# A change to a kernel

A Trainium2 kernel in raw Bass. Each change is traced through the code before it is run; then its result is given, and at the end why.

## The inputs

The reference program's inputs, by name, type and shape:

~~~text
x: float32 [12500, 64]
src: int32 [412500]
dst: int32 [412500]
edge_weight1: float32 [412500, 1]
L0_gnn_W1: float32 [64, 64]
L0_gnn_b1: float32 [64]
L0_gnn_W2: float32 [64, 64]
L0_gnn_b2: float32 [64]
L1_gnn_eW1: float32 [129, 128]
L1_gnn_eb1: float32 [128]
L1_gnn_eW2: float32 [128, 128]
L1_gnn_eb2: float32 [128]
L1_gnn_nW1: float32 [192, 128]
L1_gnn_nb1: float32 [128]
L1_gnn_nW2: float32 [128, 64]
L1_gnn_nb2: float32 [64]
~~~

## The kernel

This version passes the check below. Parts that the changes do not touch are left out, as marked.

~~~python
import concourse.bass as bass
from concourse import mybir
from contextlib import ExitStack
N_NODES = 12500
N_EDGES = 412500
P = 128
NB = 100
ROWS = NB * P
TI = 3224
LAST = N_EDGES - 127 * TI
PAD = 98 * P
GRP = 4
# ... lines 13 to 19 left out
NT = 3328
BODY = 32
HT = 16
TURNS = NT // BODY
NC = NT // P
F = 64
HID = 128
def gnn_kernel(nc, x, src, dst, ew, W1, b1, W2, b2, eW1, eb1, eW2, eb2, nW1, nb1, nW2, nb2, out):
    fp32 = mybir.dt.float32
    bf16 = mybir.dt.bfloat16
    i32 = mybir.dt.int32
    ALU = mybir.AluOpType
    ACT = mybir.ActivationFunctionType
    AX = mybir.AxisListType.X
    DS = bass.ds
    root = ExitStack()
    with root:
        def sem(name):
            return root.enter_context(nc.semaphore(name))
        s_mark = sem("s_mark")
# ... lines 40 to 42 left out
        def sbt(ctx, name, shape, dt):
            return ctx.enter_context(nc.sbuf_tensor(name, shape, dt))
        def pst(ctx, name, dt=fp32):
            return ctx.enter_context(nc.psum_tensor(name, [P, 512 if dt == fp32 else 1024], dt))
        def dram(name, shape, dt):
            return nc.dram_tensor(name, shape, dt).ap()
        recs = {"d": dram("rec_d", (P * NT, 4), i32), "s": dram("rec_s", (P * NT, 4), i32)}
        tofs = {"d": dram("tof_d", (TURNS * 2, HT), i32), "s": dram("tof_s", (TURNS * 2, HT), i32)}
        recT = dram("rec_t", (NT, 2 * P), i32)
        SD = dram("pairs", (1, 2 * EP + 2 * P), i32)
        e0d = dram("e0d", (1, NT), i32)
        tab_h = dram("tab_h", (ROWS, F), fp32)
        tab_e = dram("tab_e", (ROWS, F), fp32)
        tab_q = dram("tab_q", (ROWS, HID), fp32)
        X = sbt(root, "X", [P, NB, F], fp32)
        ACC = sbt(root, "ACC", [P, NB * (2 * F + 1)], fp32)
        acc64 = ACC[:, 0:NB * F].rearrange("p (b f) -> p b f", f=F)
        acc65 = ACC[:, 0:NB * (F + 1)].rearrange("p (b f) -> p b f", f=F + 1)
# ... lines 61 to 66 stand in the diff
        s_ld, s_fill, s_c, s_pc = sem("s_ld"), sem("s_fill"), sem("s_c"), sem("s_pc")
        s_k, s_km = sem("s_k"), sem("s_km")
        st = ExitStack()
        with st:
            E = {"s": sbt(st, "E_s", [P, TI + 1], i32), "d": sbt(st, "E_d", [P, TI + 1], i32)}
            Wt = sbt(st, "Wt", [P, TI], fp32)
            HI = {k: sbt(st, f"HI_{k}", [P, TI], bf16) for k in "sd"}
            LO = {k: sbt(st, f"LO_{k}", [P, TI], bf16) for k in "sd"}
            pair = ACC[:, 0:2 * TI].bitcast(i32).rearrange("p (t c) -> p t c", c=2)
            itmp = ACC[:, 2 * TI:3 * TI].bitcast(i32)
            junkb = ACC[:, 3 * TI:3 * TI + TI // 2].bitcast(bf16)
            tail = sbt(st, "tail", [1, 2 * P], i32)
            U = sbt(st, "U", [P, P], bf16)
            ones = sbt(st, "ones", [P, P], bf16)
            onef = sbt(st, "onef", [P, P], fp32)
            fill = sbt(st, "fill", [P, 416, 4], i32)
            oh = [sbt(st, f"oh{n}", [P, GRP, P], bf16) for n in range(2)]
# ... lines 84 to 86 left out
            posi = sbt(st, "posi", [P, HALF_T], i32)
            sloti = sbt(st, "sloti", [P, HALF_T], i32)
            idx = [sbt(st, f"idx{n}", [P, HALF_T], i32) for n in range(2)]
            rec = [sbt(st, f"rec{n}", [P, HALF_T, 4], i32) for n in range(2)]
            scr = [sbt(st, f"scr{n}", [1, 16], i32) for n in range(2)]
            run = {k: sbt(st, f"run_{k}", [P, P], fp32) for k in "sd"}
            cum = {k: sbt(st, f"cum_{k}", [P, NB], fp32) for k in "sd"}
# ... lines 94 to 96 left out
            c99 = {n: sbt(st, f"c99_{n}", [P, ND], fp32) for n in ("cnt", "nt", "tb", "st", "base", "delta", "z")}
            c99i = sbt(st, "c99i", [P, ND], i32)
            bad = sbt(st, "bad", [P, 1], fp32)
            badi = sbt(st, "badi", [P, 1], i32)
            rows = {n: sbt(st, f"rows_{n}", [NC, P], i32) for n in ("s", "d", "e")}
            e0s = [sbt(st, f"e0s{n}", [1, NT], i32) for n in range(2)]
            with nc.Block() as block:
                @block.sync
                def _(e):
# ... lines 106 to 112 left out
                    e.dma_start(X[:, 0:97, :], x[0:97 * P, :].rearrange("(b p) f -> p b f", p=P)).then_inc(s_ld, 16)
                    e.dma_start(X[0:N_NODES - 97 * P, 97, :], x[97 * P:N_NODES, :]).then_inc(s_ld, 16)
                    e.wait_ge(s_fill, 3)
# ... lines 116 to 119 left out
                    e.dma_start(SD[0:1, 0:2 * EP].rearrange("a (p t) -> (a p) t", p=P), ACC[:, 0:2 * TI].bitcast(i32)).then_inc(s_pc, 16)
# ... lines 121 to 124 left out
                def _(e):
# ... lines 126 to 128 left out
                    e.memset(X[:, :, :], 0.0).then_inc(s_c, 1)
# ... lines 130 to 147 left out
                        n += 4
                @block.gpsimd
                def _(e):
                    e.iota(iota[:, :], pattern=[[1, P]], base=0, channel_multiplier=0,
                           allow_small_or_imprecise_dtypes=True).then_inc(s_fill, 1)
                    e.iota(Tt[:, :], pattern=[[P, NC]], base=0, channel_multiplier=1, allow_small_or_imprecise_dtypes=True)
                    e.memset(fill[:, :, 1:4], 0).then_inc(s_fill, 1)
                    e.wait_ge(s_fill, 2)
                    e.memset(fill[:, :, 0:1], PAD)
                    e.memset(fill[:, :, 1:2].bitcast(fp32), -1.0).then_inc(s_fill, 1)
                    e.wait_ge(s_fill, 3)
                    e.tensor_copy(iotb[:, :], iota[:, :]).then_inc(s_fill, 1)
                    e.memset(ones[:, :], 1.0).then_inc(s_fill, 1)
                    e.memset(onef[:, :], 1.0)
                    e.memset(idn[:, :], 0.0).then_inc(s_fill, 1)
                    e.memset(U[:, :], 1.0).then_inc(s_fill, 1)
                    e.wait_ge(s_fill, 7)
# ... lines 165 to 171 stand in the diff
                pk = pst(kx, "pk")
                pr = pst(kx, "pr")
                kn = [1]
                with nc.Block() as block:
                    @block.vector
                    def _(e):
                        def link(ins):
                            kn[0] += 1
                            ins.then_inc(s_k, 1)
                            e.wait_ge(s_k, kn[0])
                        def clear(k):
                            e.memset(cum[k][:, 0:1], float(TI))
                            link(e.memset(cum[k][:, ND:NB], 0.0))
                        for k in "sd":
                            clear(k)
                        link(e.tensor_tensor(itmp, E["d"][:, 1:TI + 1], E["d"][:, 0:TI], ALU.is_lt))
                        link(e.tensor_reduce(bad[:, :], itmp, AX, ALU.max))
                        for k in "sd":
                            for b in range(1, ND):
                                link(e.tensor_scalar(junkb, HI[k][:, :], float(b), 0.0, ALU.is_ge, ALU.add, accum_out=cum[k][:, b:b + 1]))
                        e.sem_inc(s_km, 1)
                        e.wait_ge(s_km, 2)
                        for k in "ds":
                            tot = pk[:, 0:NB] if k == "d" else pk[:, 128:128 + NB]
                            c = c99
                            link(e.tensor_copy(cum[k][:, :], tot))
                            link(e.tensor_tensor(c["cnt"][:, :], cum[k][:, 0:ND], cum[k][:, 1:NB], ALU.subtract))
                            link(e.tensor_scalar(c["cnt"][:, :], c["cnt"][:, :], 127.0, None, ALU.add))
# ... lines 200 to 202 left out
                            link(e.tensor_tensor_scan(c["tb"][:, :], c["nt"][:, :], c["z"][:, :], 0.0, ALU.add, ALU.add))
                            link(e.tensor_tensor(c["tb"][:, :], c["tb"][:, :], c["nt"][:, :], ALU.subtract))
                            link(e.memset(run[k][:, :], 0.0))
                            link(e.tensor_scalar(run[k][:, 0:ND], c["tb"][:, :], 128.0, None, ALU.mult))
                            link(e.tensor_tensor(ge[:, :, :], Tt[:, :].unsqueeze(2).to_broadcast([P, NC, ND]),
                                                 c["tb"][:, :].unsqueeze(1).to_broadcast([P, NC, ND]), ALU.is_ge))
                            link(e.tensor_reduce(bT[k][:, :], ge[:, :, :], AX, ALU.add))
                            link(e.tensor_scalar(bT[k][:, :], bT[k][:, :], -1.0, None, ALU.add))
                            if k == "d":
                                link(e.scalar_tensor_tensor(c["st"][:, :], cum[k][:, 0:ND], -1.0,
                                                            cum[k][:, 0:1].to_broadcast([P, ND]), ALU.mult, ALU.add))
# ... lines 214 to 216 left out
                                link(e.tensor_tensor(gd[:, :, :], ge[:, :, :], c["delta"][:, :].unsqueeze(1).to_broadcast([P, NC, ND]),
                                                     ALU.mult))
                                link(e.tensor_reduce(e0[:, :], gd[:, :, :], AX, ALU.add))
                                link(e.scalar_tensor_tensor(e0[:, :], Tt[:, :], 128.0, e0[:, :], ALU.mult, ALU.add))
# ... lines 221 to 224 left out
                        for n, k in enumerate("sde"):
                            link(e.tensor_copy(rows[k][:, :], pr[0:NC, n * P:(n + 1) * P]))
                    @block.tensor
                    def _(e):
                        e.wait_ge(s_km, 1)
                        e.matmul(pk[:, 0:NB], lhsT=onef[:, :], rhs=cum["d"][:, :], start=True, stop=True)
                        e.matmul(pk[:, 256:257], lhsT=onef[:, :], rhs=bad[:, :], start=True, stop=True)
                        e.matmul(pk[:, 128:128 + NB], lhsT=onef[:, :], rhs=cum["s"][:, :], start=True, stop=True).then_inc(s_km, 1)
                        e.wait_ge(s_km, 3)
                        e.transpose(pr[0:NC, 0:P], bT["s"][:, :], idn[:, :])
                        e.transpose(pr[0:NC, P:2 * P], bT["d"][:, :], idn[:, :])
                        e.transpose(pr[0:NC, 2 * P:3 * P], e0[:, :], idn[:, :]).then_inc(s_km, 1)
                z0 = sem("z0")
                with nc.Block() as block:
                    @block.sync
                    def _(e):
                        for k in "sd":
                            e.dma_start(tofs[k].rearrange("(c a) t -> c (a t)", c=NC), rows[k][:, :]).then_inc(z0, 16)
# ... lines 243 to 251 left out
            def sort(key, other, guard=None, beside=None):
# ... lines 253 to 260 left out
                q_oh, q_r, q_v, q_i = sem(f"q_oh{key}"), sem(f"q_r{key}"), sem(f"q_v{key}"), sem(f"q_i{key}")
                q_s = [sem(f"q_s{key}{n}") for n in range(2)]
                NV = SB_GROUPS * 6 + 2 * 7
                px = ExitStack()
                with px:
                    R = [pst(px, f"R{key}{n}") for n in range(2)]
                    T = [pst(px, f"T{key}{n}") for n in range(2)]
                    rn = run[key]
                    with nc.Block() as block:
                        @block.vector
                        @guarded
                        def _(e):
                            e.sem_inc(q_v, 1)
                            with e.Fori(0, S_TURNS) as i:
                                n = 0
                                def did(ins):
                                    nonlocal n
                                    ins.then_inc(q_v, 1)
# ... lines 279 to 282 left out
                                for g in range(SB_GROUPS):
                                    need(n)
                                    if g == 0:
                                        e.wait_ge(q_r, i * SB_GROUPS + 1)
                                        onehots(e, oh[0], HI[key], i, 0).then_inc(q_oh, 1)
                                    if g + 1 < SB_GROUPS:
                                        e.wait_ge(q_r, i * SB_GROUPS + (g + 1))
                                        onehots(e, oh[(g + 1) % 2], HI[key], i, g + 1).then_inc(q_oh, 1)
# ... lines 291 to 320 left out
                        def _(e):
                            e.sem_inc(q_r, 1)
                            with e.Fori(0, S_TURNS) as i:
                                for g in range(SB_GROUPS):
# ... lines 325 to 333 left out
                                    for k in range(GRP):
                                        last = e.matmul(T[b][:, 0:P], lhsT=ones[:, :], rhs=oh[b][:, k, :], start=k == 0, stop=k == GRP - 1)
                                    last.then_inc(q_r, 1)
# ... lines 337 to 351 left out
            z1 = [sem(f"z1{h}") for h in range(2)]
            def runs(block):
                def half(e, h):
                    regs = [e.alloc_register(f"rr{h}_{n}") for n in range(HT)]
                    with e.Fori(0, TURNS) as i:
                        e.load(regs, e0s[h][0:1, DS(i * BODY + h * HT, HT)])
                        for t in range(HT):
                            o = e.snap(regs[t], min_val=0, max_val=EP)
                            e.dma_start(recT[DS(i * BODY + (h * HT + t), 1), :], SD[0:1, DS(o * 2, 2 * P)]).then_inc(z1[h], 16)
# ... lines 361 to 365 left out
            with tx:
# ... lines 367 to 371 left out
                t_l, t_f, t_p, t_r, t_s = sem("t_l0"), sem("t_f"), sem("t_p"), sem("t_r"), [sem("t_s0"), sem("t_s1")]
                t_l = [t_l, sem("t_l1")]
                rv = recs["d"].rearrange("(s t) c -> s t c", s=P)
                with nc.Block() as block:
                    @block.sync
                    def _(e):
                        for c in range(NC + 1):
# ... lines 379 to 382 left out
                            if c >= 1:
                                q = c - 1
                                e.wait_ge(t_r, 2 * q + 4)
                                e.dma_start(rv[:, q * P:(q + 1) * P, :], RD[q % 2][:, :, :]).then_inc(t_s[q % 2], 16)
# ... lines 387 to 389 left out
                    def _(e):
# ... lines 391 to 393 left out
                        e.tensor_scalar(b128[:, :], bT["d"][:, :], 128.0, None, ALU.mult).then_inc(t_f, 1)
# ... lines 395 to 410 left out
                    def _(e):
                        for c in range(NC):
# ... lines 413 to 416 left out
                            e.transpose(pq[c % 2][:, P:2 * P], TF[c % 2][:, 1, :], idn[:, :]).then_inc(t_p, 1)
            z2 = sem("z2")
# ... lines 419 to 432 left out
        nW = {}
# ... lines 434 to 447 left out
        s_n = sem("s_n")
        s_na = sem("s_na")
        s_w = sem("s_w")
        s_h0 = sem("s_h0")
        nn = [0]
        na = [0]
        def layernorm_relu(e, sq):
            def link(ins):
                nn[0] += 1
                ins.then_inc(s_n, 1)
# ... lines 458 to 467 left out
        def ln_act(e, target):
            e.wait_ge(s_n, target)
            e.activation(sm["m"][:, :], sm["v"][:, :], ACT.Sqrt, bias=eps[:, 0:1], scale=1.0 / F).then_inc(s_na, 1)
# ... lines 471 to 486 left out
        s_rec = [sem(f"s_rec{h}") for h in range(2)]
        s_g = [sem(f"s_g{k}") for k in range(BODY)]
        s_oh, s_pe, s_add, s_pre = sem("s_oh"), sem("s_pe"), sem("s_add"), sem("s_pre")
        nhop = [0]
        def hop(table, k, count=False):
            W = F + 1 if count else F
            r = nhop[0]
            nhop[0] += 1
            rv = recs[k].rearrange("(s t) c -> s t c", s=P)
            b_rec, b_g, b_oh, b_pe, b_add = r * TURNS * 32, r * TURNS * 16, r * TURNS * 2, r * TURNS * 8, r * (TURNS * BODY + 17)
            cx = ExitStack()
            with cx:
                G = sbt(cx, f"G{r}", [P, BODY, W], fp32)
                rb = [sbt(cx, f"rb{r}{h}", [P, HT, 4], i32) for h in range(2)]
                tb = [sbt(cx, f"tb{r}{h}", [1, HT], i32) for h in range(2)]
                O = [sbt(cx, f"O{r}{h}", [P, HT, P], fp32) for h in range(2)]
                ps = [pst(cx, f"ps{r}{b}") for b in range(8)]
                with nc.Block() as block:
                    @block.sync
                    def _(e):
                        with e.Fori(0, TURNS) as i:
                            for h in range(2):
                                e.wait_ge(s_add, i * BODY + (b_add + 1 + h * HT))
                                e.dma_start(rb[h][:, :, :], rv[:, DS(i * BODY + h * HT, HT), :]).then_inc(s_rec[h], 16)
                                e.dma_start(tb[h][:, :], tofs[k][DS(i * 2 + h, 1), :]).then_inc(s_rec[h], 16)
                    @block.gpsimd
                    def _(e):
                        with e.Fori(0, TURNS) as i:
                            for h in range(2):
                                wait_here(e, s_rec[h], i * 32 + (b_rec + 32))
                                for t in range(HT):
                                    s = h * HT + t
                                    e.indirect_dma_start(G[:, s, 0:F], None, table,
                                                         bass.IndirectOffsetOnAxis(ap=rb[h][:, t, 0:1], axis=0)).then_inc(s_g[s], 16)
                    @block.tensor
                    def _(e):
                        with e.Fori(0, TURNS) as i:
                            for h in range(2):
                                e.wait_ge(s_oh, i * 2 + (b_oh + h + 1))
                                for t in range(HT):
                                    s = h * HT + t
                                    e.wait_ge(s_g[s], i * 16 + (b_g + 16))
                                    ins = e.matmul(ps[s // 4][:, (s % 4) * W:(s % 4 + 1) * W], lhsT=O[h][:, t, :], rhs=G[:, s, :],
                                                   start=True, stop=True)
                                    if s % 4 == 3:
                                        ins.then_inc(s_pe, 1)
                    @block.vector
                    def _(e):
                        e.memset(ACC[:, 0:NB * W], 0.0).then_inc(s_add, 17)
                        if count:
                            e.memset(G[:, :, F:W], 1.0)
                        regs = [e.alloc_register(f"hr{r}_{n}") for n in range(HT)]
                        with e.Fori(0, TURNS) as i:
                            def onehot(h):
                                e.wait_ge(s_rec[h], i * 32 + (b_rec + 32))
                                e.tensor_tensor(O[h][:, :, :], rb[h][:, :, 1:2].bitcast(fp32).to_broadcast([P, HT, P]),
                                                iota[:, :].unsqueeze(1).to_broadcast([P, HT, P]), ALU.is_equal).then_inc(s_oh, 1)
                            onehot(0)
                            for h in range(2):
# ... lines 546 to 548 left out
                                for t in range(HT):
# ... lines 550 to 553 left out
                                    e.wait_ge(s_add, i * BODY + (b_add + 17 + s))
                                    e.tensor_tensor(ACC[:, DS(o * W, W)], ACC[:, DS(o * W, W)], ps[s // 4][:, (s % 4) * W:(s % 4 + 1) * W],
                                                    ALU.add).then_inc(s_add, 1)
        def scale(e, k, count):
# ... lines 558 to 565 left out
            e.tensor_tensor(Hn, acc[:, :, 0:F], cinv[k][:, :].unsqueeze(2).to_broadcast([P, NB, F]), ALU.mult).then_inc(s_n, 1)
# ... lines 567 to 578 left out
        s_w2 = sem("s_w2")
        nst = [0]
        s_t, s_tc, s_m, s_o = sem("s_t"), sem("s_tc"), sem("s_m"), sem("s_o")
        GB = 4
        NG = NB // GB
        nlin = [0]
        def linear(name, w, finish):
# ... lines 586 to 588 left out
            cx = ExitStack()
            with cx:
# ... lines 591 to 594 left out
                with nc.Block() as block:
                    @block.tensor
                    def _(e):
                        for g in range(NG + 1):
                            if g < NG:
                                if g >= 2:
                                    e.wait_ge(s_tc, b + g - 1)
                                for j in range(GB):
                                    ins = e.transpose(pt[g % 2][0:F, j * P:(j + 1) * P], Hn[:, g * GB + j, :], idn[:, :])
                                ins.then_inc(s_t, 1)
                            if g >= 1:
# ... lines 606 to 609 left out
                                for j in range(GB):
                                    ins = e.matmul(po[q % 2][:, j * n:(j + 1) * n], lhsT=hT[q % 2][:, j, :], rhs=w[:, :], start=True, stop=True)
                                ins.then_inc(s_m, 1)
                    @block.scalar
                    def _(e):
                        for g in range(NG):
# ... lines 616 to 618 left out
                            e.activation(hT[g % 2][:, :, :].rearrange("p j n -> p (j n)"), pt[g % 2][0:F, :], ACT.Copy).then_inc(s_tc, 1)
# ... lines 620 to 624 left out
        def bc(t, n):
            return t[:, :].unsqueeze(1).to_broadcast([P, GB, n])
        def store_block(table, v):
            w = nst[0]
            nst[0] += 16
            with nc.Block() as block:
                @block.sync
                def _(e):
                    e.dma_start(table.rearrange("(b p) f -> p b f", p=P), v).then_inc(s_w2, 16)
                    e.wait_ge(s_w2, w + 16)
# ... lines 635 to 641 left out
        linear("a", nW["W1s"], lambda e, g, p: e.tensor_tensor(acc64[:, g * GB:(g + 1) * GB, :], p, bc(nW["b1s"], F), ALU.add))
# ... lines 643 to 647 left out
        store_block(tab_h, Hn)
        hop(tab_h, "d")
        scale_store("d", tab_e)
        hop(tab_e, "s")
        with nc.Block() as block:
            @block.vector
            def _(e):
                scale(e, "s", False)
        linear("b", nW["W2s"], lambda e, g, p: e.tensor_tensor(acc64[:, g * GB:(g + 1) * GB, :], p, bc(nW["b2s"], F), ALU.add))
        n0 = nn[0]
        nn[0] += 1
        with nc.Block() as block:
            na[0] += 1
            @block.scalar
            def _(e):
                ln_act(e, n0 + 6)
            @block.vector
            def _(e):
                e.tensor_tensor(X[:, :, :], X[:, :, :], acc64, ALU.add).then_inc(s_n, 1)
# ... lines 667 to 673 stand in the diff
            linear("q", nW["eW1b"], lambda e, g, p: e.tensor_copy(Qt[:, g * GB:(g + 1) * GB, :], p))
            store_block(tab_q, Qt[:, :, :])
        big = ExitStack()
        with big:
            P3 = sbt(big, "P3", [P, NB, 3, HID], bf16)
            px = ExitStack()
            with px:
                rem = [sbt(px, f"rem{n}", [P, GB, HID], fp32) for n in range(2)]
                s_sp = sem("s_sp")
                nsp = [0]
                def split(e, g, p):
                    def link(ins):
                        nsp[0] += 1
                        ins.then_inc(s_sp, 1)
                        e.wait_ge(s_sp, nsp[0])
                    bs = slice(g * GB, (g + 1) * GB)
                    link(e.tensor_copy(P3[:, bs, 0, :], p))
                    link(e.tensor_tensor(rem[0][:, :, :], p, P3[:, bs, 0, :], ALU.subtract))
                    link(e.tensor_copy(P3[:, bs, 1, :], rem[0][:, :, :]))
# ... lines 693 to 714 stand in the diff
                Pf = P3[:, :, :, :].rearrange("p b c h -> p (b c h)")
# ... lines 716 to 854 stand in the diff
            OUT = sbt(fx, "OUT", [P, NB, F], fp32)
            hT = [sbt(fx, f"fhT{n}", [F, 512], fp32) for n in range(2)]
            aT = [sbt(fx, f"faT{n}", [P, 512], fp32) for n in range(2)]
            u = [sbt(fx, f"fu{n}", [P, 512], fp32) for n in range(2)]
            ph = pst(fx, "ph")
# ... lines 860 to 870 stand in the diff
                    e.wait_ge(f_l, 48)
                @block.tensor
                def _(e):
                    e.wait_ge(f_l, 16)
                    for g in range(NG + 2):
                        if g < NG:
                            e.wait_ge(f_hc, g)
                            e.wait_ge(f_ac, g)
                            for j in range(GB):
                                e.transpose(ph[0:F, j * P:(j + 1) * P], H1[:, g * GB + j, :], idn[:, :])
                                ins = e.transpose(pa[:, j * P:(j + 1) * P], ACC[:, (g * GB + j) * HID:(g * GB + j + 1) * HID], idn[:, :])
                            ins.then_inc(f_t, 1)
                        if 1 <= g <= NG:
                            q = g - 1
                            e.wait_ge(f_hc, q + 1)
                            e.wait_ge(f_ac, q + 1)
                            if q >= 2:
                                e.wait_ge(f_s, q - 1)
                            e.matmul(pu[q % 2][:, :], lhsT=nW["nW1a"][:, :], rhs=hT[q % 2][:, :], start=True, stop=False)
                            e.matmul(pu[q % 2][:, :], lhsT=nW["nW1b"][:, :], rhs=aT[q % 2][:, :], start=False, stop=True).then_inc(f_u, 1)
                        if 2 <= g:
                            q = g - 2
                            e.wait_ge(f_s, q + 1)
                            if q >= 2:
                                e.wait_ge(f_v, q - 1)
                            for j in range(GB):
                                ins = e.matmul(po[q % 2][:, j * F:(j + 1) * F], lhsT=u[q % 2][:, j * P:(j + 1) * P], rhs=nW["nW2s"][:, :],
                                               start=True, stop=True)
                            ins.then_inc(f_o, 1)
                @block.scalar
                def _(e):
                    for g in range(NG + 1):
                        if g < NG:
                            e.wait_ge(f_t, g + 1)
                            if g >= 2:
                                e.wait_ge(f_u, g - 1)
                            e.activation(hT[g % 2][:, :], ph[0:F, :], ACT.Copy).then_inc(f_hc, 1)
                        if g >= 1:
                            q = g - 1
                            e.wait_ge(f_u, q + 1)
                            if q >= 2:
                                e.wait_ge(f_o, q - 1)
# ... lines 913 to 918 stand in the diff
                            if g >= 2:
                                e.wait_ge(f_u, g - 1)
                            e.tensor_copy(aT[g % 2][:, :], pa[:, :]).then_inc(f_ac, 1)
                        if g >= 2:
                            q = g - 2
                            v = OUT[:, q * GB:(q + 1) * GB, :]
                            e.wait_ge(f_o, q + 1)
                            e.tensor_tensor(v, po[q % 2][:, 0:GB * F].rearrange("p (j n) -> p j n", n=F), bc(nW["nb2s"], F),
                                            ALU.add).then_inc(f_b, 1)
                            e.wait_ge(f_b, q + 1)
                            e.tensor_tensor(v, v, X[:, q * GB:(q + 1) * GB, :], ALU.add).then_inc(f_v, 1)
_INS = ['x', 'src', 'dst', 'edge_weight1', 'L0_gnn_W1', 'L0_gnn_b1', 'L0_gnn_W2', 'L0_gnn_b2', 'L1_gnn_eW1', 'L1_gnn_eb1',
        'L1_gnn_eW2', 'L1_gnn_eb2', 'L1_gnn_nW1', 'L1_gnn_nb1', 'L1_gnn_nW2', 'L1_gnn_nb2']
def kernel(**inputs):
    import numpy as np
    import concourse.bacc as bacc
# ... lines 935 to 944 left out
    args.append(nc.dram_tensor("out_0", (N_NODES, F), mb.dt.float32, kind="ExternalOutput").ap())
# ... lines 946 to 948 left out
~~~

## The check

Each version is built for the chip and then run in the instruction-level simulator with its race detector on. The run must end, and the outputs must be finite and agree with the reference within bounds. A version can fail by a data race, a semaphore race, a deadlock, NaN or inf, wrong values, a read of memory that it has not written, or a refusal by the build. The simulator fills memory that was never written with NaN and refuses most reads of bytes that still belong to an earlier tile.

## Change 1, to the kernel above

~~~diff
--- before.py
+++ after.py
@@ -61,6 +61,7 @@
         Hn = ACC[:, NB * (F + 1):NB * (2 * F + 1)].rearrange("p (b f) -> p b f", f=F)
         idn = sbt(root, "idn", [P, P], fp32)
         iota = sbt(root, "iota", [P, P], fp32)
+        idb = sbt(root, "idb", [P, P], bf16)
         iotb = sbt(root, "iotb", [P, P], bf16)
         cinv = {"d": sbt(root, "cinv_d", [P, NB], fp32), "s": sbt(root, "cinv_s", [P, NB], fp32)}
         eps = sbt(root, "eps", [P, 1], fp32)
@@ -165,7 +166,9 @@
                     e.affine_select(out=U[:, :], in_=U[:, :], compare_op=ALU.is_gt, fill=0.0, base=0,
                                     pattern=[[1, P]], channel_multiplier=-1)
                     e.affine_select(out=idn[:, :], in_=idn[:, :], compare_op=ALU.not_equal, fill=1.0, base=0,
-                                    pattern=[[-1, P]], channel_multiplier=1)
+                                    pattern=[[-1, P]], channel_multiplier=1).then_inc(s_fill, 1)
+                    e.wait_ge(s_fill, 8)
+                    e.tensor_copy(idb[:, :], idn[:, :])
             kx = ExitStack()
             with kx:
                 ge, gd = (ACC[:, n * NC * ND:(n + 1) * NC * ND].rearrange("p (c b) -> p c b", b=ND) for n in range(2))
@@ -667,7 +670,9 @@
                 e.wait_ge(s_n, n0 + 1)
                 layernorm_relu(e, acc64)
         tab_n = dram("tab_n", (ROWS, F), fp32)
+        tab_x = dram("tab_x", (ROWS, F), fp32)
         store_block(tab_n, Hn)
+        store_block(tab_x, X[:, :, :])
         qx = ExitStack()
         with qx:
             Qt = sbt(qx, "Qt", [P, NB, HID], fp32)
@@ -693,22 +698,26 @@
                     link(e.tensor_tensor(rem[1][:, :, :], rem[0][:, :, :], P3[:, bs, 1, :], ALU.subtract))
                     return e.tensor_copy(P3[:, bs, 2, :], rem[1][:, :, :])
                 linear("p", nW["eW1a"], split)
-            l_rec = [sem(f"l_rec{h}") for h in range(2)]
-            l_oh, l_w, l_t, l_tc, l_p, l_y, l_2, l_zb, l_z, l_a, l_add = (
-                sem(f"l_{n}") for n in ("oh", "w", "t", "tc", "p", "y", "2", "zb", "z", "a", "add"))
+            LQ, LT = 4, BODY // 4
+            l_rec = [sem(f"l_rec{h}") for h in range(LQ)]
+            l_oh, l_ob, l_w, l_t, l_tc, l_p, l_y, l_2, l_zb, l_z, l_a, l_add = (
+                sem(f"l_{n}") for n in ("oh", "ob", "w", "t", "tc", "p", "y", "2", "zb", "z", "a", "add"))
             b_g = nhop[0] * TURNS * 16
+            CR = BODY - LT + 1
+            tofl = tofs["s"].rearrange("a (h t) -> (a h) t", t=LT)
             rv = recs["s"].rearrange("(s t) c -> s t c", s=P)
             cx = ExitStack()
             with cx:
                 G = sbt(cx, "GL", [P, BODY, HID], fp32)
-                rb = [sbt(cx, f"rbL{h}", [P, HT, 4], i32) for h in range(2)]
-                tb = [sbt(cx, f"tbL{h}", [1, HT], i32) for h in range(2)]
-                O = [sbt(cx, f"OL{h}", [P, HT, P], fp32) for h in range(2)]
+                rb = [sbt(cx, f"rbL{h}", [P, LT, 4], i32) for h in range(LQ)]
+                tb = [sbt(cx, f"tbL{h}", [1, LT], i32) for h in range(LQ)]
+                O = [sbt(cx, f"OL{h}", [P, LT, P], fp32) for h in range(LQ)]
                 ST = [sbt(cx, f"ST{n}", [P, 512], bf16) for n in range(2)]
+                Ob = [X[:, LT * h:LT * h + LT, :].bitcast(bf16) for h in range(LQ)]
                 Y = sbt(cx, "Y", [P, 512], fp32)
                 Zb = sbt(cx, "Zb", [P, 512], fp32)
                 Z = sbt(cx, "Z", [P, 512], fp32)
-                pT = [pst(cx, f"pT{n}") for n in range(2)]
+                pT = [pst(cx, f"pT{n}", bf16) for n in range(2)]
                 pP = [pst(cx, f"pP{n}") for n in range(2)]
                 p2 = [pst(cx, f"p2{n}") for n in range(2)]
                 pA = [pst(cx, f"pA{n}") for n in range(2)]
@@ -716,139 +725,130 @@
                 NGL = BODY // 4
                 def done(e, s, i, g):
                     e.wait_ge(s, i * NGL + (g + 3))
+                def skewed(e, stages):
+                    def turn(i, first, last):
+                        for g in range(NGL if not last else len(stages) - 1):
+                            for n, stage in enumerate(stages):
+                                if stage and (g >= n or not first) and (g < n or not last):
+                                    stage(i, g - n)
+                    turn(0, True, False)
+                    with e.Fori(1, TURNS) as i:
+                        turn(i, False, False)
+                    turn(TURNS, False, True)
                 with nc.Block() as block:
                     @block.sync
                     def _(e):
                         with e.Fori(0, TURNS) as i:
-                            for h in range(2):
-                                e.wait_ge(l_add, i * BODY + (1 + h * HT))
-                                e.dma_start(rb[h][:, :, :], rv[:, DS(i * BODY + h * HT, HT), :]).then_inc(l_rec[h], 16)
-                                e.dma_start(tb[h][:, :], tofs["s"][DS(i * 2 + h, 1), :]).then_inc(l_rec[h], 16)
+                            for h in range(LQ):
+                                e.wait_ge(l_add, i * BODY + (CR - BODY + (h + 1) * LT))
+                                e.dma_start(rb[h][:, :, :], rv[:, DS(i * BODY + h * LT, LT), :]).then_inc(l_rec[h], 16)
+                                e.dma_start(tb[h][:, :], tofl[DS(i * LQ + h, 1), :]).then_inc(l_rec[h], 16)
                     @block.gpsimd
                     def _(e):
                         with e.Fori(0, TURNS) as i:
-                            for h in range(2):
+                            for h in range(LQ):
                                 wait_here(e, l_rec[h], i * 32 + 32)
-                                for t in range(HT):
-                                    s = h * HT + t
+                                for t in range(LT):
+                                    s = h * LT + t
                                     e.indirect_dma_start(G[:, s, :], None, tab_q,
                                                          bass.IndirectOffsetOnAxis(ap=rb[h][:, t, 0:1], axis=0)).then_inc(s_g[s], 16)
                     @block.tensor
                     def _(e):
                         for s in (l_t, l_p, l_2, l_a):
                             e.sem_inc(s, 2)
-                        regs = [e.alloc_register(f"lp_{n}") for n in range(HT)]
-                        with e.Fori(0, TURNS) as i:
-                            def stage_t(g):
-                                if g % 4 == 0:
-                                    e.wait_ge(l_oh, i * 2 + (g // 4 + 1))
-                                done(e, l_tc, i, g - 2)
-                                for j in range(4):
-                                    ins = e.transpose(pT[g % 2][:, j * P:(j + 1) * P], O[g // 4][:, (g % 4) * 4 + j, :], idn[:, :])
-                                ins.then_inc(l_t, 1)
-                            def stage_p(g):
-                                if g % 4 == 0:
-                                    e.load(regs, tb[g // 4][0:1, :])
-                                done(e, l_tc, i, g)
-                                done(e, l_w, i, g)
-                                done(e, l_y, i, g - 2)
-                                for j in range(4):
-                                    s = g * 4 + j
-                                    o = e.snap(regs[(g % 4) * 4 + j], min_val=0, max_val=NB - 1)
-                                    for c in range(3):
-                                        e.matmul(pP[g % 2][:, j * P:(j + 1) * P], lhsT=Pf[:, DS(o * (3 * HID) + c * HID, HID)],
-                                                 rhs=ST[g % 2][:, j * P:(j + 1) * P], start=c == 0, stop=False)
-                                    ins = e.matmul(pP[g % 2][:, j * P:(j + 1) * P], lhsT=G[:, s, :], rhs=idn[:, :], start=False, stop=True)
-                                ins.then_inc(l_p, 1)
-                            def stage_2(g):
-                                done(e, l_y, i, g)
-                                done(e, l_zb, i, g - 2)
-                                for j in range(4):
-                                    ins = e.matmul(p2[g % 2][:, j * P:(j + 1) * P], lhsT=Y[:, j * P:(j + 1) * P], rhs=nW["eW2s"][:, :],
-                                                   start=True, stop=True)
-                                ins.then_inc(l_2, 1)
-                            def stage_a(g):
-                                done(e, l_z, i, g)
-                                e.wait_ge(l_add, i * BODY + (17 + g * 4 - 4))
-                                for j in range(4):
-                                    ins = e.matmul(pA[g % 2][:, j * P:(j + 1) * P], lhsT=O[g // 4][:, (g % 4) * 4 + j, :],
-                                                   rhs=Z[:, j * P:(j + 1) * P], start=True, stop=True)
-                                ins.then_inc(l_a, 1)
-                            for g in range(NGL + 3):
-                                if g < NGL:
-                                    stage_t(g)
-                                if 1 <= g <= NGL:
-                                    stage_p(g - 1)
-                                if 2 <= g <= NGL + 1:
-                                    stage_2(g - 2)
-                                if 3 <= g:
-                                    stage_a(g - 3)
+                        regs = [e.alloc_register(f"lp_{n}") for n in range(LT)]
+                        def stage_t(i, g):
+                            if g % 2 == 0:
+                                e.wait_ge(l_ob, i * LQ + (g // 2 + 1))
+                            done(e, l_tc, i, g - 2)
+                            for j in range(4):
+                                ins = e.transpose(pT[g % 2][:, j * P:(j + 1) * P], Ob[g // 2][:, (g % 2) * 4 + j, :], idb[:, :])
+                            ins.then_inc(l_t, 1)
+                        def stage_p(i, g):
+                            if g % 2 == 0:
+                                e.load(regs, tb[g % NGL // 2][0:1, :])
+                            done(e, l_tc, i, g)
+                            done(e, l_w, i, g)
+                            done(e, l_y, i, g - 2)
+                            for j in range(4):
+                                s = g % NGL * 4 + j
+                                o = e.snap(regs[s % LT], min_val=0, max_val=NB - 1)
+                                for c in range(3):
+                                    e.matmul(pP[g % 2][:, j * P:(j + 1) * P], lhsT=Pf[:, DS(o * (3 * HID) + c * HID, HID)],
+                                             rhs=ST[g % 2][:, j * P:(j + 1) * P], start=c == 0, stop=False)
+                                ins = e.matmul(pP[g % 2][:, j * P:(j + 1) * P], lhsT=G[:, s, :], rhs=idn[:, :], start=False, stop=True)
+                            ins.then_inc(l_p, 1)
+                        def stage_2(i, g):
+                            done(e, l_y, i, g)
+                            done(e, l_zb, i, g - 2)
+                            for j in range(4):
+                                ins = e.matmul(p2[g % 2][:, j * P:(j + 1) * P], lhsT=Y[:, j * P:(j + 1) * P], rhs=nW["eW2s"][:, :],
+                                               start=True, stop=True)
+                            ins.then_inc(l_2, 1)
+                        def stage_a(i, g):
+                            done(e, l_z, i, g)
+                            e.wait_ge(l_add, i * BODY + (CR + g * 4 - 4))
+                            for j in range(4):
+                                s = g % NGL * 4 + j
+                                ins = e.matmul(pA[g % 2][:, j * P:(j + 1) * P], lhsT=O[s // LT][:, s % LT, :],
+                                               rhs=Z[:, j * P:(j + 1) * P], start=True, stop=True)
+                            ins.then_inc(l_a, 1)
+                        skewed(e, [stage_t, stage_p, stage_2, stage_a])
                     @block.scalar
                     def _(e):
                         for s in (l_tc, l_y, l_z):
                             e.sem_inc(s, 2)
-                        with e.Fori(0, TURNS) as i:
-                            def copy_t(g):
-                                done(e, l_t, i, g)
-                                done(e, l_p, i, g - 2)
-                                e.activation(ST[g % 2][:, :], pT[g % 2][:, :], ACT.Copy).then_inc(l_tc, 1)
-                            for g in range(NGL + 2):
-                                if g < NGL:
-                                    copy_t(g)
-                                if 1 <= g <= NGL:
-                                    q = g - 1
-                                    done(e, l_p, i, q)
-                                    done(e, l_2, i, q - 1)
-                                    e.activation(Y[:, :], pP[q % 2][:, :], ACT.Silu, bias=nW["eb1s"][:, 0:1]).then_inc(l_y, 1)
-                                if 2 <= g:
-                                    q = g - 2
-                                    done(e, l_zb, i, q)
-                                    done(e, l_a, i, q - 1)
-                                    e.activation(Z[:, :], Zb[:, :], ACT.Silu).then_inc(l_z, 1)
+                        def copy_t(i, g):
+                            if g % 2 == 0:
+                                e.wait_ge(l_oh, i * LQ + (g // 2 + 1))
+                                e.activation(Ob[g // 2], O[g // 2][:, :, :], ACT.Copy).then_inc(l_ob, 1)
+                            done(e, l_t, i, g)
+                            done(e, l_p, i, g - 2)
+                            e.activation(ST[g % 2][:, :], pT[g % 2][:, 0:512], ACT.Copy).then_inc(l_tc, 1)
+                        def silu_1(i, g):
+                            done(e, l_p, i, g)
+                            done(e, l_2, i, g - 1)
+                            e.activation(Y[:, :], pP[g % 2][:, :], ACT.Silu, bias=nW["eb1s"][:, 0:1]).then_inc(l_y, 1)
+                        def silu_2(i, g):
+                            done(e, l_zb, i, g)
+                            done(e, l_a, i, g - 1)
+                            e.activation(Z[:, :], Zb[:, :], ACT.Silu).then_inc(l_z, 1)
+                        skewed(e, [copy_t, silu_1, silu_2])
                     @block.vector
                     def _(e):
-                        e.memset(ACC[:, 0:NB * HID], 0.0).then_inc(l_add, 17)
+                        e.memset(ACC[:, 0:NB * HID], 0.0).then_inc(l_add, CR)
                         e.sem_inc(l_zb, 2)
                         e.sem_inc(l_w, 2)
-                        regs = [e.alloc_register(f"la_{n}") for n in range(HT)]
-                        with e.Fori(0, TURNS) as i:
-                            def onehot(h):
-                                e.wait_ge(l_rec[h], i * 32 + 32)
-                                e.tensor_tensor(O[h][:, :, :], rb[h][:, :, 1:2].bitcast(fp32).to_broadcast([P, HT, P]),
-                                                iota[:, :].unsqueeze(1).to_broadcast([P, HT, P]), ALU.is_equal).then_inc(l_oh, 1)
-                            def weight(g):
-                                for j in range(4):
-                                    s = g * 4 + j
-                                    e.wait_ge(s_g[s], i * 16 + (b_g + 16))
-                                    ins = e.scalar_tensor_tensor(G[:, s, :], nW["w1b"][:, :], rb[s // HT][:, s % HT, 2:3].bitcast(fp32),
-                                                                 G[:, s, :], ALU.mult, ALU.add)
-                                ins.then_inc(l_w, 1)
-                            def bias2(g):
-                                done(e, l_2, i, g)
-                                done(e, l_z, i, g - 1)
-                                e.tensor_tensor(Zb[:, :].rearrange("p (j n) -> p j n", n=HID), p2[g % 2][:, :].rearrange("p (j n) -> p j n", n=HID),
-                                                nW["eb2s"][:, :].unsqueeze(1).to_broadcast([P, 4, HID]), ALU.add).then_inc(l_zb, 1)
-                            def add(g):
-                                if g % 4 == 0:
-                                    e.load(regs, tb[g // 4][0:1, :])
-                                done(e, l_a, i, g)
-                                for j in range(4):
-                                    s = g * 4 + j
-                                    o = e.snap(regs[s % HT], min_val=0, max_val=NB - 1)
-                                    e.wait_ge(l_add, i * BODY + (17 + s))
-                                    e.tensor_tensor(ACC[:, DS(o * HID, HID)], ACC[:, DS(o * HID, HID)], pA[g % 2][:, j * P:(j + 1) * P],
-                                                    ALU.add).then_inc(l_add, 1)
-                            for g in range(NGL + 3):
-                                if g == 0:
-                                    onehot(0)
-                                if g < NGL:
-                                    weight(g)
-                                if g == 2:
-                                    onehot(1)
-                                if 2 <= g <= NGL + 1:
-                                    bias2(g - 2)
-                                if 3 <= g:
-                                    add(g - 3)
+                        regs = [e.alloc_register(f"la_{n}") for n in range(LT)]
+                        def onehot(i, h):
+                            e.wait_ge(l_rec[h], i * 32 + 32)
+                            e.tensor_tensor(O[h][:, :, :], rb[h][:, :, 1:2].bitcast(fp32).to_broadcast([P, LT, P]),
+                                            iota[:, :].unsqueeze(1).to_broadcast([P, LT, P]), ALU.is_equal).then_inc(l_oh, 1)
+                        def weight(i, g):
+                            if g % 2 == 0:
+                                onehot(i, g // 2)
+                            for j in range(4):
+                                s = g * 4 + j
+                                e.wait_ge(s_g[s], i * 16 + (b_g + 16))
+                                ins = e.scalar_tensor_tensor(G[:, s, :], nW["w1b"][:, :], rb[s // LT][:, s % LT, 2:3].bitcast(fp32),
+                                                             G[:, s, :], ALU.mult, ALU.add)
+                            ins.then_inc(l_w, 1)
+                        def bias2(i, g):
+                            done(e, l_2, i, g)
+                            done(e, l_z, i, g - 1)
+                            e.tensor_tensor(Zb[:, :].rearrange("p (j n) -> p j n", n=HID), p2[g % 2][:, :].rearrange("p (j n) -> p j n", n=HID),
+                                            nW["eb2s"][:, :].unsqueeze(1).to_broadcast([P, 4, HID]), ALU.add).then_inc(l_zb, 1)
+                        def add(i, g):
+                            if g % 2 == 0:
+                                e.load(regs, tb[g % NGL // 2][0:1, :])
+                            done(e, l_a, i, g)
+                            for j in range(4):
+                                s = g % NGL * 4 + j
+                                o = e.snap(regs[s % LT], min_val=0, max_val=NB - 1)
+                                e.wait_ge(l_add, i * BODY + (CR + g * 4 + j))
+                                e.tensor_tensor(ACC[:, DS(o * HID, HID)], ACC[:, DS(o * HID, HID)], pA[g % 2][:, j * P:(j + 1) * P],
+                                                ALU.add).then_inc(l_add, 1)
+                        skewed(e, [weight, None, bias2, add])
         fx = ExitStack()
         with fx:
             H1 = sbt(fx, "H1", [P, NB, F], fp32)
@@ -860,11 +860,12 @@
             pa = pst(fx, "pa")
             pu = [pst(fx, f"pu{n}") for n in range(2)]
             po = [pst(fx, f"pof{n}") for n in range(2)]
-            f_l, f_t, f_hc, f_ac, f_u, f_s, f_o, f_v, f_b = (sem(f"f_{n}") for n in ("l", "t", "hc", "ac", "u", "s", "o", "v", "b"))
+            f_x, f_l, f_t, f_hc, f_ac, f_u, f_s, f_o, f_v, f_b = (sem(f"f_{n}") for n in ("x", "l", "t", "hc", "ac", "u", "s", "o", "v", "b"))
             with nc.Block() as block:
                 @block.sync
                 def _(e):
                     e.dma_start(H1[:, :, :], tab_n.rearrange("(b p) f -> p b f", p=P)).then_inc(f_l, 16)
+                    e.dma_start(X[:, :, :], tab_x.rearrange("(b p) f -> p b f", p=P)).then_inc(f_x, 16)
                     e.wait_ge(f_v, NG)
                     e.dma_start(out[0:97 * P, :].rearrange("(b p) f -> p b f", p=P), OUT[:, 0:97, :]).then_inc(f_l, 16)
                     e.dma_start(out[97 * P:N_NODES, :], OUT[0:N_NODES - 97 * P, 97, :]).then_inc(f_l, 16)
@@ -913,6 +914,7 @@
                             e.activation(u[q % 2][:, :], pu[q % 2][:, :], ACT.Silu, bias=nW["nb1s"][:, 0:1]).then_inc(f_s, 1)
                 @block.vector
                 def _(e):
+                    e.wait_ge(f_x, 16)
                     for g in range(NG + 2):
                         if g < NG:
                             e.wait_ge(f_t, g + 1)
~~~

### Trace

1. Hunks in order.
   - `idb` `[P, P]` bf16 is added at root scope.
   - The last `affine_select` on `idn` gains `.then_inc(s_fill, 1)`, followed by a wait for 8 and a copy into `idb`.
   - DRAM `tab_x` is added and `X` is stored to it.
   - `rb`, `tb`, `O` and `l_rec` go from two pieces of 16 to four of 8. `l_ob`, `CR` and `tofl` are new. `Ob` is a bf16 view of `X`. `pT` becomes bf16.
   - `skewed` runs the stages across turn borders. All five engine bodies are renumbered.
   - `f_x` is added, with a reload of `X` and a vector wait for it.

2. `idb`. Increments of `s_fill` on gpsimd: iota 1, memset 2, memset of -1.0 3, `iotb` 4, `ones` 5, `idn` 6, `U` 7. These already meet `e.wait_ge(s_fill, 7)`, so the new increment makes 8 and only it can complete that wait. The copy reads `idn` after the wait. It is fp32 to bf16 in SBUF, like the `iotb` copy, and 0 and 1 are exact. The first reader of `idb` is `stage_t`, many blocks later. Growth is 256 bytes per partition.

3. Space in the edge phase: `X` 25600, `ACC` 51600, `P3` 76800, `G` 16384, `O` 4·8·512 = 16384 (as before), `rb` 512, `ST` 2048, and `Y`, `Zb`, `Z` 6144. That is 195472 bytes plus small tensors and weights. Only `idb` really grows; `Ob` takes nothing new. PSUM: `pT`, `pP`, `p2`, `pA` at two banks each are 8 banks; bf16 `[P, 1024]` is still 2 KiB. Four extra semaphores are far from a visible limit.

4. Saving `X`. Is it final when stored? The last write, `e.tensor_tensor(X[:, :, :], X[:, :, :], acc64, ALU.add)`, stands in the block before `store_block(tab_n, Hn)`. `store_block(tab_x, X[:, :, :])` then waits on `s_w2` for its 16. Both sides hold 12800·64 values. All of `X` was set to 0.0 before the loads, so the padding rows hold values too. Nothing printed between this store and the final block reads `X`.

5. `Ob`. `X[:, 8h:8h+8, :]` is `[P, 8, 64]` fp32; bitcast gives `[P, 8, 128]` bf16, contiguous, matching `O[h]`. The four views cover blocks 0 to 31, disjoint. The writer is scalar in `copy_t`, after `l_oh >= i*4 + h + 1`; the reader is tensor, after `l_ob >= i*4 + h + 1`. Can scalar overwrite `Ob[0]` in turn 1 while tensor still reads turn 0? Scalar waited `done(e, l_t, 0, 0)` and `(0, 1)` itself before reaching that instruction, so no.

6. The bf16 transpose. Input, identity and output are all bf16. The Trainium skill states in PSUM that 2-byte transposes write pairs as one word and land rightly for unit step, even length and 4-byte start; `j*P` with 128 elements meets that. It also says transposes overwrite, so bank clearing harms nothing, as no sum lives in `pT`. ScalarE reads bf16 from PSUM at element alignment, `pT[g % 2][:, 0:512]`, exactly the four transposes' columns. The one-hot values are exact.

7. `skewed` by hand for tensor, 4 stages.
   - First turn: slot 0 t(0); slot 1 t(1), p(0); slot 3 t(3), p(2), 2(1), a(0); slot 7 t(7), p(6), 2(5), a(4).
   - Turn 1 slot 0: t(0), p(-1), 2(-2), a(-3), i.e. old groups 7, 6, 5.
   - Last, i = 104: slot 0 p(-1), 2(-2), a(-3); slot 1 2(-1), a(-2); slot 2 a(-1). Each group runs once.
   - Scalar drains two slots. Vector's `None` keeps bias2 at lag 2 and add at lag 3.
   - Parity: -1 % 2 = 1 as 7 % 2. `g % NGL` maps -3 to 5.

8. Counts. `done` waits i·8+g+3 with a start of 2, so it means group g finished; at i=1, g=-1 it is 10 = 2+8. CR = 25. Sync thresholds at i=0 are 1, 9, 17, 25, all met by the memset's 25. At i=1, h=0 the threshold is 33, after tiles 0–7; h=3 needs 57 = 25+32. `add` at i=1, g=-3, j=0 waits 32+25-12 = 45, after 20 adds, right for tile 20. `stage_a` waits i·32+25+4g-4, so group g-2 has left `pA[g % 2]`. The last add waits 104·32+25-4+3 = 3352, which is 25+3327.

9. Reuse of `rb`, `tb`, `G`, `O`. The reload for piece h follows the eight adds of that piece. Those adds wait `l_a`, whose matmuls read `O`; that chain includes `l_z`, `l_zb`, `l_2`, `l_y` and `l_p`, so `G` was read and `tb` loaded by tensor. Vector loads `tb` itself before its adds. Scalar's cast of `O` precedes `l_ob`, hence the chain. `onehot` then waits `l_rec[h] >= i*32 + 32`, both DMAs whole, since the next pair on that semaphore is not yet issued. The Trainium skill's DMA page makes only the full count a completion, which this satisfies.

10. Registers across the border. Tensor loads `regs` at p(6) from `tb[3]` and uses `regs[4..7]` at p(-1) in the next trip, with no load between. Vector loads at add(4), slot 7, uses them at add(-3), then loads `tb[3]` at add(-2). Is `tb[3]` still old there? Its reload needs 25+32i, i.e. every old add, so yes. Each use calls `e.snap` afresh. Does tensor load `tb` only after it landed? p(g) for even g follows t(g), which waited `l_ob`, after `l_oh`, after `l_rec`.

11. Addresses. `tofl` views `(208, 16)` as `(416, 8)`; row `i*4+h` reaches 415. `rv` starts at i·32+8h, ending at 3328.

12. Deadlock. At absolute slot G, vector's weight needs adds through G-7 (even G) and has done through G-4. Scalar's cast needs onehot(G), vector's first work. t(G) needs the cast, then p(G-1) needs copy_t(G-1), weight(G-1) and silu_1(G-3). silu_1(G-1) needs p(G-1) and 2(G-2); 2(G-2) needs silu_1(G-2) and bias2(G-4). bias2(G-2) needs 2(G-2) and silu_2(G-3). silu_2(G-2) needs bias2(G-2) and a(G-3); a(G-3) needs silu_2(G-3) and add(G-5). All point to earlier work. Single-buffered `Y`, `Zb`, `Z` are kept by waits on `l_2`, `l_z` and `l_a` for g-1.

13. Final block. Sync reloads all of `X` with `f_x`; vector waits 16 before its loop, and only vector reads `X` there. `tab_x` was completed under `s_w2`, waited by sync itself. `f_l` still totals 48.

14. No fault was found. The riskiest access is the scalar write into `Ob` over `X`: closed by `store_block(tab_x, X[:, :, :])`, by scalar's own `done(e, l_t, i, g)` and by `e.wait_ge(f_x, 16)`. What remains open is the build's handling of registers carried over the loop border. The forecast is a pass.

Verdict before the run: it passes the check (chance of passing: 85 in 100).

### Result

The version passed the check.

## Why change 1 passed

A near version deadlocked:

~~~text
DeadlockException: Deadlock detected!
simulate(): machine quiescent with 6 timeline(s) still parked — deadlock:
  Core 0: DVE waits for SP, SP waits for DVE.
  The program has branches, so an instruction said to be still to come may never run.
  Core 0: DVE is stuck at I-12340 (TensorTensor, kernel.py:822): l_rec1 (Sem179) is 32 and must be >= 64. SP I-9654 (DMACopy, kernel.py:741) adds 16 on each pass of its loop, and SP is stuck in that loop at I-14126; 1 more instruction would add to it.
[cut]
~~~

From that version to this one (the hunks that bear on the fault; 5 others are left out):

~~~diff
--- before.py
+++ after.py
@@ -699,17 +699,20 @@
                     return e.tensor_copy(P3[:, bs, 2, :], rem[1][:, :, :])
                 linear("p", nW["eW1a"], split)
-            l_rec = [sem(f"l_rec{h}") for h in range(2)]
+            LQ, LT = 4, BODY // 4
+            l_rec = [sem(f"l_rec{h}") for h in range(LQ)]
             l_oh, l_ob, l_w, l_t, l_tc, l_p, l_y, l_2, l_zb, l_z, l_a, l_add = (
                 sem(f"l_{n}") for n in ("oh", "ob", "w", "t", "tc", "p", "y", "2", "zb", "z", "a", "add"))
             b_g = nhop[0] * TURNS * 16
+            CR = BODY - LT + 1
+            tofl = tofs["s"].rearrange("a (h t) -> (a h) t", t=LT)
             rv = recs["s"].rearrange("(s t) c -> s t c", s=P)
             cx = ExitStack()
             with cx:
                 G = sbt(cx, "GL", [P, BODY, HID], fp32)
-                rb = [sbt(cx, f"rbL{h}", [P, HT, 4], i32) for h in range(2)]
-                tb = [sbt(cx, f"tbL{h}", [1, HT], i32) for h in range(2)]
-                O = [sbt(cx, f"OL{h}", [P, HT, P], fp32) for h in range(2)]
+                rb = [sbt(cx, f"rbL{h}", [P, LT, 4], i32) for h in range(LQ)]
+                tb = [sbt(cx, f"tbL{h}", [1, LT], i32) for h in range(LQ)]
+                O = [sbt(cx, f"OL{h}", [P, LT, P], fp32) for h in range(LQ)]
                 ST = [sbt(cx, f"ST{n}", [P, 512], bf16) for n in range(2)]
-                Ob = [X[:, 16 * h:16 * h + 16, :].bitcast(bf16) for h in range(2)]
+                Ob = [X[:, LT * h:LT * h + LT, :].bitcast(bf16) for h in range(LQ)]
                 Y = sbt(cx, "Y", [P, 512], fp32)
                 Zb = sbt(cx, "Zb", [P, 512], fp32)
@@ -737,15 +740,15 @@
                     def _(e):
                         with e.Fori(0, TURNS) as i:
-                            for h in range(2):
-                                e.wait_ge(l_add, i * BODY + (1 + h * HT))
-                                e.dma_start(rb[h][:, :, :], rv[:, DS(i * BODY + h * HT, HT), :]).then_inc(l_rec[h], 16)
-                                e.dma_start(tb[h][:, :], tofs["s"][DS(i * 2 + h, 1), :]).then_inc(l_rec[h], 16)
+                            for h in range(LQ):
+                                e.wait_ge(l_add, i * BODY + (CR - BODY + (h + 1) * LT))
+                                e.dma_start(rb[h][:, :, :], rv[:, DS(i * BODY + h * LT, LT), :]).then_inc(l_rec[h], 16)
+                                e.dma_start(tb[h][:, :], tofl[DS(i * LQ + h, 1), :]).then_inc(l_rec[h], 16)
                     @block.gpsimd
                     def _(e):
                         with e.Fori(0, TURNS) as i:
-                            for h in range(2):
+                            for h in range(LQ):
                                 wait_here(e, l_rec[h], i * 32 + 32)
-                                for t in range(HT):
-                                    s = h * HT + t
+                                for t in range(LT):
+                                    s = h * LT + t
                                     e.indirect_dma_start(G[:, s, :], None, tab_q,
                                                          bass.IndirectOffsetOnAxis(ap=rb[h][:, t, 0:1], axis=0)).then_inc(s_g[s], 16)
@@ -814,23 +817,21 @@
                     @block.vector
                     def _(e):
-                        e.memset(ACC[:, 0:NB * HID], 0.0).then_inc(l_add, 17)
+                        e.memset(ACC[:, 0:NB * HID], 0.0).then_inc(l_add, CR)
                         e.sem_inc(l_zb, 2)
                         e.sem_inc(l_w, 2)
-                        regs = [e.alloc_register(f"la_{n}") for n in range(HT)]
+                        regs = [e.alloc_register(f"la_{n}") for n in range(LT)]
                         def onehot(i, h):
                             e.wait_ge(l_rec[h], i * 32 + 32)
-                            e.tensor_tensor(O[h][:, :, :], rb[h][:, :, 1:2].bitcast(fp32).to_broadcast([P, HT, P]),
-                                            iota[:, :].unsqueeze(1).to_broadcast([P, HT, P]), ALU.is_equal).then_inc(l_oh, 1)
+                            e.tensor_tensor(O[h][:, :, :], rb[h][:, :, 1:2].bitcast(fp32).to_broadcast([P, LT, P]),
+                                            iota[:, :].unsqueeze(1).to_broadcast([P, LT, P]), ALU.is_equal).then_inc(l_oh, 1)
                         def weight(i, g):
-                            if g == 0:
-                                onehot(i, 0)
+                            if g % 2 == 0:
+                                onehot(i, g // 2)
                             for j in range(4):
                                 s = g * 4 + j
                                 e.wait_ge(s_g[s], i * 16 + (b_g + 16))
-                                ins = e.scalar_tensor_tensor(G[:, s, :], nW["w1b"][:, :], rb[s // HT][:, s % HT, 2:3].bitcast(fp32),
+                                ins = e.scalar_tensor_tensor(G[:, s, :], nW["w1b"][:, :], rb[s // LT][:, s % LT, 2:3].bitcast(fp32),
                                                              G[:, s, :], ALU.mult, ALU.add)
                             ins.then_inc(l_w, 1)
-                            if g == 2:
-                                onehot(i, 1)
                         def bias2(i, g):
                             done(e, l_2, i, g)
~~~

The place most easily broken is the loop between the sync reload and the vector engine. `add` lags `weight` by three groups, while `onehot` needs a piece reloaded, and a reload waits for that piece's old adds.

The near version used pieces of 16. In turn 1, `onehot(i, 1)` came in `weight(2)`, ahead of `add(-1)` in the same slot. Its reload waited `l_add >= 1*32 + 1 + 16 = 49`, the memset's 17 plus all 32 adds. Vector had made 28: groups 0 to 4 in turn 0, then `add(-3)` and `add(-2)`. So `l_add` stood at 45. The message agrees: `l_rec1` is 32 and must be >= 64, with DVE and SP waiting on each other. The message does not name SP's wait, but the printed sync loop waits on nothing but `l_add`: with `l_add` at 45 its wait for h = 0 in turn 1 (33) is passed and the one for h = 1 (49) is not.

Now `onehot(i, g // 2)` runs at slots 0, 2, 4 and 6, and `CR - BODY + (h + 1) * LT` asks for 33, 41, 49 and 57 in turn 1, i.e. 8, 16, 24 and 32 adds. Vector has made 20, 28, 36 and 44 by then, 12 to spare each time. The rule comes from the code: an engine must not wait for a reload that needs its own later adds.

On a chip. No chip run of this version is shown, and a pass in the simulator leaves that open.

The trace in hindsight. The forecast was right. Step 12 decided it: "weight needs adds through G-7 (even G) and has done through G-4" is exactly the margin the near version lacked.

Step 4 is false in "Nothing printed between this store and the final block reads `X`": `stage_t` reads bytes of `X` through `Ob`. It is the stored values that nobody reads before the reload.

The pass settles step 14's doubt about registers carried over the loop border, in the simulator. Step 14 called the write into `Ob` the riskiest access; the near version shows that the reload cycle was the place that broke.

To carry over. When a loop is skewed so that old adds run in the next turn, count the adds finished before each wait on a reloaded piece, against the adds that the reload itself waits for. A larger piece needs more of them.
